# A change to a kernel

A Trainium2 kernel in raw Bass. Each change is traced through the code before it is run; then its result is given, and at the end why.

## The inputs

From the reference program:

~~~python
kernel_name = 'mk_audio_tower_d1_tok_audfeat512_r4_428c8b'
~~~

The reference program's inputs, by name, type and shape:

~~~text
x: float32 [16, 512, 128]
L0_tok_W0: float32 [128, 1024]
L0_tok_b0: float32 [128]
L0_tok_pos0: float32 [1, 127, 128]
L0_tok_W1: float32 [128, 2048]
L0_tok_b1: float32 [128]
L0_tok_pos1: float32 [1, 63, 128]
L0_tok_W2: float32 [128, 4096]
L0_tok_b2: float32 [128]
L0_tok_pos2: float32 [1, 31, 128]
L0_tok_scale_emb: float32 [3, 128]
L0_attn_w_qkv: float32 [384, 128]
L0_attn_w_agg: float32 [128, 128]
L0_attn_b_agg: float32 [128]
L0_ffn_expert_weights: float32 [1024, 2]
L0_ffn_expert_indices: int32 [1024, 2]
L0_ffn_w1: float32 [8, 128, 512]
L0_ffn_w2: float32 [8, 512, 128]
~~~

## The kernel

This version passes the check below. Parts that the changes do not touch are left out, as marked.

~~~python
from contextlib import ExitStack
import concourse.bass as bass
from concourse import mybir
F32 = mybir.dt.float32
F32R = mybir.dt.float32r
I32 = mybir.dt.int32
U32 = mybir.dt.uint32
ALU = mybir.AluOpType
ACT = mybir.ActivationFunctionType
AX_X = mybir.AxisListType.X
P = 128
BATCH, CTX = 16, 512
PATCHES = (8, 16, 32)
N_SCALE = tuple((CTX - p) // (p // 2) + 1 for p in PATCHES)
N_AT = (0, N_SCALE[0], N_SCALE[0] + N_SCALE[1])
N = sum(N_SCALE)
N0, N1 = P, N - P
TILE_N = (N0, N1)
NE = N + 1
NB = -(-N // 32)
TAPS = sum(PATCHES)
TAP_AT = (0, PATCHES[0], PATCHES[0] + PATCHES[1])
GROUP = 8
GROUPS = BATCH // GROUP
HEADS, DH = 8, 16
HALF = HEADS // 2
EPS = 1e-5
PHASES = 4
T_FFN, TOP_K, EXPERTS, FFN = 1024, 2, 8, 512
FC = FFN // P
N_TILES = T_FFN * TOP_K // P + EXPERTS - 1
FFN_B = -(-T_FFN // N)
FJ = 2 * FFN_B
COLS = FJ * TOP_K
def ffn_rows(b, t):
    return max(0, min(TILE_N[t], T_FFN - N * b - P * t))
# ... lines 37 to 39 left out
ROW = 132
# ... lines 41 to 47 left out
assert TILES_BEFORE[-1] == N_TILES
WT_PARTS = ((0, 4), (4, 8), (8, 16), (16, 24), (24, 32), (32, 40), (40, 48), (48, 56))
X_SUBS = (2, 2)
X_PARTS = (tuple((0, 0, 128 * m, 128 * m + 128) for m in range(4))
           + tuple((g, sub, 256 * m, 256 * m + 256) for g, sub in ((0, 1), (1, 0), (1, 1)) for m in range(2)))
def short(g, b0):
    return (0, g, ((0, 63, b0, 4), (63, 64, b0, 4))), (1, g, ((0, 63, b0, 4),))
UNITS = (*short(0, 0), (2, 0, ((0, 31, 0, 8),)), *short(0, 4), *short(1, 0), (2, 1, ((0, 31, 0, 8),)), *short(1, 4))
FIRST = 3
UNIT_AT = {0: 0, 1: 127, 2: 190}
PLAN = {-2: (0, 28, 0, 0, 0), -1: (4, 8, 0, 2, 6), 0: (18, 8, 0, 10, 12), 1: (4, 10, 0, 14, 20), 2: (4, 10, 0, 14, 20),
        3: (4, 10, 0, 14, 20), 4: (4, 10, 0, 14, 20), 5: (4, 10, 0, 14, 20), 6: (4, 10, 0, 14, 20)}
KEEP = {}
C_IDENT, C_TRI, C_ONES, C_IOTA = 0, P, 2 * P, 3 * P
C_THR = C_IOTA + COLS * EXPERTS
C_LT = C_THR + P
C_TILE = C_LT + 64
# ... lines 65 to 72 stand in the diff
    scale, g, pieces = UNITS[u]
    return [(u, k, i, c) for i in range(len(pieces)) for k in range(3) for c in range(PATCHES[scale])]
LEFT = [s for u in range(FIRST, len(UNITS)) for s in steps_of(u)]
def unit_ends():
    ends, at = {}, 0
    for c in sorted(PLAN):
        for half in range(2):
            much = sum(PLAN[c][2:] if half else PLAN[c][:2])
            for s in LEFT[at:at + much]:
                if s == steps_of(s[0])[-1]:
                    assert s is LEFT[at + much - 1], (c, half, s)
                    ends[(c, half)] = s[0]
            at += much
    assert at == len(LEFT), (at, len(LEFT))
    return ends
UNIT_ENDS = unit_ends()
def units_for(b):
    return 1 + max(u for u, (scale, g, pieces) in enumerate(UNITS)
                   if any(GROUP * g + p[2] <= b < GROUP * g + p[2] + p[3] for p in pieces))
def x_parts_for(scale, g, piece):
    first, n, b0, nb = piece
    end = (first + n - 1) * (PATCHES[scale] // 2) + PATCHES[scale]
    size = GROUP // X_SUBS[g]
    subs = range(b0 // size, (b0 + nb - 1) // size + 1)
    return 1 + max(m for m, (gg, sub, lo, hi) in enumerate(X_PARTS) if gg == g and sub in subs and lo < end)
def build(nc, x0, x1, wt, pos, bias, wqkv, wagg, bagg, consts, ew, ei, w1, w2, z0, out):
    with ExitStack() as ctx:
        def sb(name, shape, dt=F32):
            return ctx.enter_context(nc.sbuf_tensor(name, shape, dt))
        def sem(name):
            return ctx.enter_context(nc.semaphore(name))
        x_of = (x0, x1)
        bias_sb = sb("bias_sb", [P, 6])
        comb = sb("comb", [P, N])
        wqkv_sb = sb("wqkv_sb", [P, 5, P])
# ... lines 108 to 114 stand in the diff
        hb = sb("hb", [P, 4, 2, P])
        stats = sb("stats", [P, 2, 6])
        mv = sb("mv", [P, 2, 2])
        var_eps = sb("var_eps", [P, 2])
        rstd = sb("rstd", [P, 2])
        eps_t = sb("eps_t", [P, 2])
# ... lines 121 to 132 stand in the diff
        o_tok = sb("o_tok", [P, 2, NB, 32])
        rden = sb("rden", [P, 2, NB])
        o_sb = sb("o_sb", [P, NB, 2, DH])
        o_T = sb("o_T", [P, NB * 32])
        h1 = sb("h1", [P, 2, 2, P])
        h1k = sb("h1k", [P, FFN_B, 2, P])
        ew_sb = sb("ew_sb", [P, FJ, TOP_K])
        idx_u = sb("idx_u", [P, N_TILES], U32)
        counts = sb("counts", [P, 2, COLS, EXPERTS])
        ei_sb = sb("ei_sb", [P, FJ, TOP_K], I32)
        ei_f = sb("ei_f", [P, COLS])
        onehot = sb("onehot", [P, COLS, EXPERTS])
        ahead = [sb(f"ahead{i}", [P, 16 + COLS, EXPERTS]) for i in range(2)]
        rank = sb("rank", [P, COLS, EXPERTS])
        cmp_t = sb("cmp_t", [P, EXPERTS, 16])
        tiles_e = sb("tiles_e", [P, EXPERTS])
        lt_t = sb("lt_t", [P, EXPERTS, EXPERTS])
# ... lines 150 to 152 left out
        slot_f = sb("slot_f", [P, COLS])
        slot_u = sb("slot_u", [P, COLS], U32)
# ... lines 155 to 188 left out
        s_ps = ctx.enter_context(nc.psum_tensor("s_ps", [P, 4, 512], F32))
        m_ps = ctx.enter_context(nc.psum_tensor("m_ps", [P, 3, 512], F32))
        e_ps = ctx.enter_context(nc.psum_tensor("e_ps", [P, 512], F32))
        z_dram = nc.dram_tensor("z_slots", (N_TILES * P, ROW), F32, kind="Internal").ap()
        y_dram = nc.dram_tensor("y_rows", (T_FFN * TOP_K + N_TILES * P, P), F32, kind="Internal").ap()
        ident = c_sb[:, C_IDENT:C_IDENT + P]
        consts_in, small_in = sem("consts_in"), sem("small_in")
        wqkv_in, agg_in = sem("wqkv_in"), sem("agg_in")
        idx_in, ew_in = sem("idx_in"), sem("ew_in")
        x_in = [sem(f"x_in{m}") for m in range(len(X_PARTS))]
        wt_in = [sem(f"wt_in{s}") for s in range(len(WT_PARTS))]
        w1_in, w2_in = sem("w1_in"), sem("w2_in")
        zero_set, z_cleared = sem("zero_set"), sem("z_cleared")
        pads_set, psum_set = sem("pads_set"), sem("psum_set")
        consts_r = sem("consts_r")
        comb_ready = sem("comb_ready")
        w_hi_ready, w_lo_ready = sem("w_hi_ready"), sem("w_lo_ready")
        x_hi_ready, x_lo_ready = sem("x_hi_ready"), sem("x_lo_ready")
        tok_done, hT_ready = sem("tok_done"), sem("hT_ready")
        h_turned, h_ready = sem("h_turned"), sem("h_ready")
        stats_ready, mv_ready = sem("stats_ready"), sem("mv_ready")
        eps_added, rstd_ready, hb_ready = sem("eps_added"), sem("rstd_ready"), sem("hb_ready")
        z_ready, z_turned, zT_ready = sem("z_ready"), sem("z_turned"), sem("zT_ready")
# ... lines 212 to 219 stand in the diff
        agg_done, h1_ready = sem("agg_done"), sem("h1_ready")
        stored = [sem(f"stored{i}") for i in range(2)]
        route = sem("route")
        onehot_ready, counted, counts_ready, routed = (
            sem("onehot_ready"), sem("counted"), sem("counts_ready"), sem("routed"))
        stats2_ready, mv2_ready = sem("stats2_ready"), sem("mv2_ready")
        eps2_added, rstd2_ready, z2_ready = sem("eps2_added"), sem("rstd2_ready"), sem("z2_ready")
        z2_twice, idx_ready = sem("z2_twice"), sem("idx_ready")
        y_in = [sem(f"y_in{t}") for t in range(2)]
        scattered = [sem(f"scattered{i}") for i in range(2)]
        zs_in, zs_turned, zsT_ready = sem("zs_in"), sem("zs_turned"), sem("zsT_ready")
        w1_ready, w2_ready, hid_done, hidT_ready = sem("w1_ready"), sem("w2_ready"), sem("hid_done"), sem("hidT_ready")
        y_done, y_ready = sem("y_done"), sem("y_ready")
        y_out = [sem(f"y_out{i}") for i in range(2)]
        combined, final_out = sem("combined"), sem("final_out")
        block = ctx.enter_context(nc.Block())
        @block.sync
        def _(sp):
# ... lines 238 to 240 left out
            def load_x(m):
                g, sub, lo, hi = X_PARTS[m]
                ms = slice(lo // PHASES, hi // PHASES)
# ... lines 244 to 261 left out
            sp.dma_start(c_sb[:], consts).then_inc(consts_in, 16)
# ... lines 263 to 274 left out
            def store_h1(b):
                sp.wait_ge(h1_ready, b + 1)
                sp.dma_start(out[b][0:N0, :], h1[:, b % 2, 0, :]).then_inc(stored[b % 2], 16)
                sp.dma_start(out[b][N0:N, :], h1[0:N1, b % 2, 1, :]).then_inc(stored[b % 2], 16)
# ... lines 279 to 285 left out
            def load_y():
# ... lines 287 to 289 left out
                whole = (FFN_B - 1) * N
                for t in range(2):
                    last = ffn_rows(FFN_B - 1, t)
                    g = g_sb[:, FFN_B * t:FFN_B * (t + 1)].rearrange("p b k d -> p b (k d)")
                    for lo, hi in SPANS[t]:
                        sp.dma_start(g[lo:hi, 0:FFN_B - 1],
                                     y[0:whole].rearrange("(b n) d -> n b d", n=N)[P * t + lo:P * t + hi]
# ... lines 297 to 310 left out
                if c == BATCH - 1:
                    load_y()
                if c == BATCH:
                    for t in range(2):
                        sp.wait_ge(combined, FFN_B * TOP_K * (t + 1))
                        for lo, hi in SPANS[t]:
                            sp.dma_start(out[0:FFN_B].rearrange("b n d -> n b d")[P * t + lo:P * t + hi],
                                         h1k[lo:hi, :, t, :]).then_inc(final_out, 16)
                if c > FFN_B:
                    store_h1(c - 1)
            sp.wait_ge(final_out, 16 * sum(len(spans) for spans in SPANS))
            for i in range(2):
                sp.wait_ge(stored[i], 32 * len([b for b in range(FFN_B, BATCH) if b % 2 == i]))
        @block.gpsimd
        def _(pool):
            g = nc.gpsimd
# ... lines 327 to 333 stand in the diff
            g.memset(o_raw[:], 1.0)
            g.memset(v_aug[:], 0.0).then_inc(pads_set, 1)
            pool.wait_ge(pads_set, 1)
            g.memset(v_aug[:, :, :, :, DH:DH + 1], 1.0).then_inc(pads_set, 1)
            def stage1(b):
                if b == 0:
                    pool.wait_ge(agg_in, 32)
                pool.wait_ge(mv_ready, b * 2 + 2)
                g.tensor_tensor(var_eps[:], mv[:, :, 1], eps_t[:], ALU.add).then_inc(eps_added, 1)
                pool.wait_ge(eps_added, b + 1)
                g.tensor_tensor(rstd[:], var_eps[:], mhalf_t[:], ALU.pow).then_inc(rstd_ready, 1)
                pool.wait_ge(z_ready, b * 2 + 2)
                if b > 3:
                    pool.wait_ge(h1_ready, b - 3)
                g.tensor_tensor(hb[:, b % 4], h_sb[:], bagg_sb[:].unsqueeze(1).to_broadcast([P, 2, P]),
                                ALU.add).then_inc(hb_ready, 1)
            def ffn_rstd(b):
                pool.wait_ge(mv2_ready, 2 * b + 2)
                g.tensor_tensor(var_eps2[:], mv2[:, :, 1], eps_t[:], ALU.add).then_inc(eps2_added, 1)
                pool.wait_ge(eps2_added, b + 1)
                g.tensor_tensor(rstd2[:], var_eps2[:], mhalf_t[:], ALU.pow).then_inc(rstd2_ready, 1)
            def two_rows(b):
# ... lines 356 to 361 left out
                ids = c_sb[:, C_IDS:C_IDS + COLS].rearrange("p (t b k) -> p t b k", t=2, k=TOP_K)
# ... lines 363 to 369 left out
            def first_scores(b, blk):
                pool.wait_ge(s1_done, 2 * b + blk + 1)
            def second_scores(b, blk):
                pool.wait_ge(s2_done, 2 * b + blk + 1)
# ... lines 374 to 441 left out
                if 0 <= b < FFN_B and paced:
                    second_scores(c, 1)
                    scatter(b, 1, 0)
                if 0 <= c - 1 < FFN_B:
                    ffn_rstd(c - 1)
        @block.scalar
        def _(act):
            s = nc.scalar
            def h_copy(b):
                act.wait_ge(h_turned, b + 1)
                if b:
                    act.wait_ge(hb_ready, b)
                    act.wait_ge(z_ready, 2 * b)
                s.copy(h_sb[:], m_ps[:, 1, 0:2 * P].rearrange("p (t d) -> p t d", t=2)).then_inc(h_ready, 1)
            def zT_copy(b):
                act.wait_ge(z_turned, b + 1)
# ... lines 458 to 469 stand in the diff
                for f in range(2):
                    s.activation(probs[0:n, blk, 2 * f:2 * f + 2].rearrange("p t u n -> p t (u n)"),
                                 s_ps[0:n, 2 * f:2 * f + 2, 0:2 * NE], ACT.Exp,
                                 scale=DH ** -0.5).then_inc(probs_ready, 1)
            def o_raw_copy(b):
                act.wait_ge(pv_done, b + 1)
                if b:
                    act.wait_ge(o_tok_ready, b)
                s.copy(o_raw[:].rearrange("p r j i -> p r (j i)")[:, :, 0:N],
                       m_ps[:, 0, 0:2 * N].rearrange("p (r n) -> p r n", r=2)).then_inc(o_raw_ready, 1)
            def gelu(n, i):
                if not (0 <= n < ROUNDS and i < ROUND_TILES[n]):
                    return
                act.wait_ge(hid_done, TILES_BEFORE[n] + i + 1)
                s.activation(hidT[:, i].rearrange("p c s -> p (c s)"), e_ps[:] if i % 2 else m_ps[:, 1, :],
                             ACT.Gelu).then_inc(hidT_ready, 1)
            def load_table(func):
                s.activation(warm[func][:], c_sb[:, C_SGN:C_SGN + 1], func)
            def hi_w(n):
                lo, hi = WT_PARTS[n]
                act.wait_ge(wt_in[n], 16)
                s.copy(w_hi[:, lo:hi], w_raw[:, lo:hi]).then_inc(w_hi_ready, 1)
            def hi_x(m):
                g, sub, lo, hi = X_PARTS[m]
                act.wait_ge(x_in[m], 16)
                ms = slice(lo // PHASES, hi // PHASES)
                s.copy(x_hi[g][:, sub, :, ms], x_raw[g][:, sub, :, ms]).then_inc(x_hi_ready, 1)
            def counts_copy():
                act.wait_ge(counted, 2)
                s.copy(counts[:].rearrange("p a c e -> p (a c e)"),
                       s_ps[:, 3, 0:2 * COLS * EXPERTS]).then_inc(counts_ready, 1)
# ... lines 501 to 552 left out
        def _(dve):
            v = nc.vector
            v.memset(m_ps[:], 0.0).then_inc(psum_set, 1)
            def hT_evac(u):
                scale, g, pieces = UNITS[u]
                bank = s_ps[:, u] if u < FIRST else e_ps
                dve.wait_ge(tok_done, u + 1)
                at = 0
                for i, (first, n, b0, nb) in enumerate(pieces):
                    a = UNIT_AT[scale] + first
# ... lines 563 to 566 left out
                    ins = v.tensor_tensor(
                        hT[:, g, b0:b0 + nb, a:a + n].rearrange("p (s b) n -> p s b n", s=subs), ps,
                        comb[:, a:a + n].unsqueeze(1).unsqueeze(1).to_broadcast([P, subs, nb // subs, n]),
                        ALU.add)
                ins.then_inc(hT_ready, 1)
            def lo_w(n):
                lo, hi = WT_PARTS[n]
                dve.wait_ge(w_hi_ready, n + 1)
                v.tensor_tensor(w_lo[:, lo:hi], w_raw[:, lo:hi], w_hi[:, lo:hi].bitcast(F32),
                                ALU.subtract).then_inc(w_lo_ready, 1)
            def lo_x(m):
                g, sub, lo, hi = X_PARTS[m]
                dve.wait_ge(x_hi_ready, m + 1)
                ms = slice(lo // PHASES, hi // PHASES)
                v.tensor_tensor(x_lo[g][:, sub, :, ms], x_raw[g][:, sub, :, ms],
                                x_hi[g][:, sub, :, ms].bitcast(F32), ALU.subtract).then_inc(x_lo_ready, 1)
            steps = [0]
            def link(ins):
                steps[0] += 1
                ins.then_inc(route, 1)
                dve.wait_ge(route, steps[0])
# ... lines 588 to 594 stand in the diff
                    cs = comb[:, N_AT[i]:N_AT[i] + N_SCALE[i]]
                    v.tensor_scalar(cs, cs, bias_sb[:, i:i + 1], bias_sb[:, 3 + i:4 + i], ALU.add,
                                    ALU.add).then_inc(comb_ready, 1)
                for a in ahead:
                    v.memset(a[:, 0:16, :], 0.0).then_inc(comb_ready, 1)
                dve.wait_ge(comb_ready, 5)
            def route_onehot():
                dve.wait_ge(idx_in, 16)
                link(v.tensor_copy(ei_f[:], ei_sb[:].rearrange("p j k -> p (j k)")))
                v.tensor_tensor(onehot[:], ei_f[:].unsqueeze(2).to_broadcast([P, COLS, EXPERTS]),
                                c_sb[:, C_IOTA:C_IOTA + COLS * EXPERTS].rearrange("p (c e) -> p c e", e=EXPERTS),
                                ALU.is_equal).then_inc(onehot_ready, 1)
            def route_ahead():
                dve.wait_ge(counts_ready, 1)
                link(v.tensor_copy(ahead[0][:, 16:], counts[:, 0]))
                at = 0
                for d in (1, 2, 4, 8, 16):
                    link(v.tensor_tensor(ahead[1 - at][:, 16:], ahead[at][:, 16:],
                                         ahead[at][:, 16 - d:16 + COLS - d], ALU.add))
                    at = 1 - at
            def route_tiles():
                total = ahead[1][:, 15 + COLS, :]
                link(v.tensor_tensor(cmp_t[:], total.unsqueeze(2).to_broadcast([P, EXPERTS, 16]),
                                     c_sb[:, C_THR:C_THR + P].rearrange("p (e m) -> p e m", m=16), ALU.is_gt))
                link(v.tensor_reduce(tiles_e[:], cmp_t[:], AX_X, ALU.add))
                link(v.tensor_tensor(lt_t[:], tiles_e[:].unsqueeze(1).to_broadcast([P, EXPERTS, EXPERTS]),
                                     c_sb[:, C_LT:C_LT + 64].rearrange("p (e f) -> p e f", f=EXPERTS), ALU.mult))
                link(v.tensor_reduce(base_e[:], lt_t[:], AX_X, ALU.add))
                link(v.tensor_tensor(end_e[:], base_e[:], tiles_e[:], ALU.add))
                link(v.tensor_scalar(base_s[:], base_e[:], float(P), None, ALU.mult))
            def route_slots():
                link(v.tensor_tensor(rank[:], ahead[1][:, 15:15 + COLS, :], counts[:, 1], ALU.add))
                link(v.tensor_tensor(rank[:], rank[:], base_s[:].unsqueeze(1).to_broadcast([P, COLS, EXPERTS]), ALU.add))
                v.tensor_tensor(te_t[:], end_e[:].unsqueeze(1).to_broadcast([P, N_TILES, EXPERTS]),
                                c_sb[:, C_TILE:C_TILE + N_TILES * EXPERTS].rearrange("p (i e) -> p i e", e=EXPERTS),
                                ALU.is_le)
                link(v.tensor_tensor(rank[:], rank[:], onehot[:], ALU.mult))
                v.tensor_reduce(te_f[:], te_t[:], AX_X, ALU.add)
                link(v.tensor_reduce(slot_f[:], rank[:], AX_X, ALU.add))
                v.tensor_copy(slot_u[:], slot_f[:])
                v.tensor_scalar(te_i[:], te_f[:], float(EXPERTS - 1), None, ALU.min).then_inc(routed, 1)
            def ln_stats(b):
                dve.wait_ge(h_ready, b + 1)
                for t in range(2):
                    v.bn_stats(stats[:, t, :], h_sb[:, t, :]).then_inc(stats_ready, 1)
                dve.wait_ge(stats_ready, b * 2 + 2)
                for t in range(2):
                    v.bn_aggr(mv[:, t, :], stats[:, t, :]).then_inc(mv_ready, 1)
            def ln_z(b):
                dve.wait_ge(rstd_ready, b + 1)
                for t in range(2):
                    v.tensor_scalar(z_sb[:, t, :], h_sb[:, t, :], mv[:, t, 0:1], rstd[:, t:t + 1],
# ... lines 647 to 660 stand in the diff
                    dve.wait_ge(pads_set, 2)
                v.tensor_copy(v_aug[:, b % 2, :, :, 0:DH],
                              m_ps[:, 0, 0:2 * P].rearrange("p (t h d) -> p t h d", t=2, h=HEADS)).then_inc(v_ready, 1)
            def maxima(b, blk):
                n = TILE_N[blk]
# ... lines 666 to 676 stand in the diff
                            o_raw[:].rearrange("p r j i -> p (r j i)")).then_inc(o_tok_ready, 1)
            def norm(b):
                dve.wait_ge(o_tok_ready, b + 1)
                v.reciprocal(rden[:], o_tok[:, :, :, DH]).then_inc(rden_ready, 1)
                dve.wait_ge(rden_ready, b + 1)
                v.tensor_tensor(o_sb[:].rearrange("p j r d -> p r j d"), o_tok[:, :, :, 0:DH],
                                rden[:].unsqueeze(3).to_broadcast([P, 2, NB, DH]), ALU.mult).then_inc(o_ready, 1)
                dve.wait_ge(o_ready, b + 1)
                if b:
                    dve.wait_ge(agg_done, b)
                v.transpose(o_T[:], o_sb[:].rearrange("p j r d -> p (j r d)")).then_inc(oT_ready, 1)
            def residual(b):
                dve.wait_ge(agg_done, b + 1)
                dve.wait_ge(hb_ready, b + 1)
                if b < FFN_B:
                    dst = h1k[:, b]
                else:
                    dst = h1[:, b % 2]
                    if b - 2 >= FFN_B:
                        dve.wait_ge(stored[b % 2], 32 * ((b - FFN_B) // 2))
                v.tensor_tensor(dst, m_ps[:, 2, 0:2 * P].rearrange("p (t d) -> p t d", t=2),
                                hb[:, b % 4], ALU.add).then_inc(h1_ready, 1)
# ... lines 699 to 705 left out
            def ffn_z(b):
# ... lines 707 to 709 left out
                for t in range(2):
                    v.tensor_scalar(z2[:, b % 2, t, 0, 0:P], h1k[:, b, t, :], mv2[:, t, 0:1], rstd2[:, t:t + 1],
                                    ALU.subtract, ALU.mult).then_inc(z2_ready, 1)
            def combine(t):
                dve.wait_ge(ew_in, 16)
                dve.wait_ge(y_in[t], 16 * (len(SPANS[t]) + 1))
                for k in range(TOP_K):
                    for b in range(FFN_B):
# ... lines 718 to 720 left out
                        v.scalar_tensor_tensor(out=h1k[0:n, b, t, :], in0=g_sb[0:n, j, k, :],
                                               scalar=ew_sb[0:n, j, k:k + 1], in1=h1k[0:n, b, t, :],
                                               op0=ALU.mult, op1=ALU.add).then_inc(combined, 1)
# ... lines 724 to 759 left out
            for c in range(-2, BATCH + 1):
                n = c - E0
                if (c - 1, 1) in UNIT_ENDS:
                    hT_evac(UNIT_ENDS[(c - 1, 1)])
                y_evac(n - 1)
                if 0 <= c < BATCH:
                    maxima(c, 0)
                if c == 0:
                    v_copy(0)
                    lo_x(7)
                if 0 <= c - 2 < FFN_B:
                    ffn_z(c - 2)
                if n == 0:
                    zsT_evac(0)
                if 0 <= c < BATCH:
                    maxima(c, 1)
                if c == BATCH:
                    combine(0)
# ... lines 778 to 784 stand in the diff
                    zsT_evac(n + 1)
                if c - 1 >= 0:
                    norm(c - 1)
                if 0 <= c + 1 < BATCH:
                    q_low(c + 1)
                if c + 2 < BATCH:
                    ln_stats(c + 2)
# ... lines 792 to 797 stand in the diff
                if c == -2:
                    route_tiles()
                    lo_x(6)
                if 0 < c + 1 < BATCH:
                    v_copy(c + 1)
                if c == 1:
                    lo_x(8)
                if c == 2:
                    lo_x(9)
                if c == BATCH:
                    combine(1)
                if c - 1 >= 0:
                    residual(c - 1)
                if 0 <= c - 1 < FFN_B:
                    ffn_stats(c - 1)
        @block.tensor
        def _(pe):
            def tok(u, k, i, c):
                scale, g, pieces = UNITS[u]
                part = [n for n, (lo, hi) in enumerate(WT_PARTS) if lo == TAP_AT[scale] + c]
                if part and k == 0:
                    pe.wait_ge(w_hi_ready, part[0] + 1)
                if part and k == 2:
                    pe.wait_ge(w_lo_ready, part[0] + 1)
                first, n, b0, nb = pieces[i]
                st, t = PATCHES[scale] // 2, TAP_AT[scale] + c
# ... lines 824 to 829 left out
                bank = s_ps[:, u] if u < FIRST else e_ps
                ms = slice(m0, m0 + (n - 1) * step + 1, step)
                if subs == 1:
                    dst = bank[:, at:at + n * nb].rearrange("p (n b) -> p n b", n=n)
                    src = x_part[:, s0, c % PHASES, ms, :]
                else:
                    dst = bank[:, at:at + n * nb].rearrange("p (s n b) -> p s n b", s=subs, n=n)
                    src = x_part[:, s0:s0 + subs, c % PHASES, ms, :]
                mm = pe.matmul(dst, w_part[:, t, :], src,
                               start=(k == 0 and c == 0), stop=(k == 2 and c == PATCHES[scale] - 1))
                if (u, k, i, c) == steps_of(u)[-1]:
                    mm.then_inc(tok_done, 1)
            def tok_waits(u, k, i):
                scale, g, pieces = UNITS[u]
                if k == 0:
                    if i == 0 and u > FIRST:
                        pe.wait_ge(hT_ready, u)
                    pe.wait_ge(x_hi_ready, x_parts_for(scale, g, pieces[i]))
                elif k == 1:
                    pe.wait_ge(x_lo_ready, x_parts_for(scale, g, pieces[i]))
# ... lines 850 to 861 left out
            def h_turn(b):
                pe.wait_ge(hT_ready, units_for(b))
                if b >= 2:
                    pe.wait_ge(k_ready, b - 1)
# ... lines 866 to 869 left out
                pe.transpose(m_ps[:, 1, 0:P], h[:, 0:N0], ident)
                pe.transpose(m_ps[0:N1, 1, P:2 * P], h[:, N0:N], ident).then_inc(h_turned, 1)
            def z_turn(b):
# ... lines 873 to 875 left out
                pe.transpose(m_ps[:, 2, 0:N0], z_sb[:, 0, :], ident)
                pe.transpose(m_ps[:, 2, N0:N], z_sb[0:N1, 1, :], ident[0:N1, 0:N1]).then_inc(z_turned, 1)
            def project_q(b):
                pe.wait_ge(zT_ready, b + 1)
                if b >= 2:
                    pe.wait_ge(o_raw_ready, b - 1)
                elif b == 1:
                    pe.wait_ge(v_ready, 1)
                for u in range(2):
                    mm = pe.matmul(m_ps[:, 0, u * N:(u + 1) * N], wqkv_sb[:, u, :], zT[:], start=True, stop=True)
                mm.then_inc(q_done, 1)
            def project_k(b):
                if b + 1 < BATCH:
                    pe.wait_ge(h_ready, b + 2)
                else:
                    pe.wait_ge(hidT_ready, N_TILES - 1)
                for u in range(2):
                    mm = pe.matmul(m_ps[:, 1, u * N:(u + 1) * N], wqkv_sb[:, 2 + u, :], zT[:], start=True, stop=True)
                mm.then_inc(k_done, 1)
            def project_v(b):
                pe.wait_ge(q_ready, b + 1)
# ... lines 897 to 906 stand in the diff
            def s1(b, blk):
# ... lines 908 to 913 stand in the diff
                        pe.wait_ge(hT_ready, FIRST)
# ... lines 915 to 924 stand in the diff
                if b + 1 < BATCH:
                    pe.wait_ge(zT_ready, b + 2)
                else:
                    pe.wait_ge(h1_ready, b - 1)
                for blk in range(2):
                    n = TILE_N[blk]
                    w = P if blk == 0 else NE - P
# ... lines 932 to 954 stand in the diff
                pe.wait_ge(v_ready, min(b + 2, BATCH))
                for r in range(2):
                    bank = m_ps[:, 0, r * N:(r + 1) * N]
                    for blk in range(2):
                        n = TILE_N[blk]
                        for t in range(HALF):
                            mm = pe.matmul(bank[32 * t:32 * t + 32, :], v_aug[0:n, b % 2, blk, HALF * r + t, :],
                                           probs[0:n, blk, t, r, 0:N], start=(blk == 0), stop=(blk == 1))
                mm.then_inc(pv_done, 1)
# ... lines 964 to 970 stand in the diff
                pe.matmul(m_ps[0:N1, 2, P:2 * P], o_T[:, N0:N], wagg_sb[:], start=True,
                          stop=True).then_inc(agg_done, 1)
            def zs_turn(n):
                if not 0 <= n < ROUNDS:
                    return
                pe.wait_ge(zs_in, 16 * (n + 1))
                if n:
                    pe.wait_ge(hidT_ready, TILES_BEFORE[n - 1] + 2)
                else:
                    pe.wait_ge(hT_ready, len(UNITS))
                    pe.wait_ge(w2_in, 16)
                for i in range(ROUND_TILES[n]):
                    mm = pe.transpose(e_ps[:, i * P:(i + 1) * P], zs[:, i, 0:P], ident)
                mm.then_inc(zs_turned, 1)
            def hidden(n, i):
                if not (0 <= n < ROUNDS and i < ROUND_TILES[n]):
# ... lines 987 to 989 left out
                if i == 0:
                    pe.wait_ge(k_ready, min(E0 + n + 1, BATCH))
# ... lines 992 to 996 left out
                for c in range(FC):
                    mm = pe.matmul((e_ps if i % 2 else m_ps[:, 1])[:, c * P:(c + 1) * P],
                                   w1_now[:, i, c * P:(c + 1) * P], zsT[:, i, :], start=True, stop=True)
                mm.then_inc(hid_done, 1)
            def down(n, lo, hi):
                if not 0 <= n < ROUNDS:
                    return
                for i in range(lo, min(hi, ROUND_TILES[n])):
# ... lines 1005 to 1008 left out
                    for c in range(FC):
                        mm = pe.matmul(e_ps[:, i * P:(i + 1) * P], hidT[:, i, c, :],
                                       w2_now[:, i, c, :],
                                       start=(c == 0), stop=(c == FC - 1))
                    if i == ROUND_TILES[n] - 1:
                        mm.then_inc(y_done, 1)
            pe.wait_ge(zero_set, 1)
            for _ in range(16):
                pe.matmul(e_ps[:, 0:P], zero[:], zero[:], start=True, stop=True)
            for u in range(FIRST):
                for s in steps_of(u):
                    if s[3] == 0:
                        tok_waits(*s[0:3])
                        if u == 2 and s[1:3] == (2, 0):
                            pe.wait_ge(consts_in, 16)
                            pe.wait_ge(onehot_ready, 1)
                            oh, cols = onehot[:].rearrange("p c e -> p (c e)"), COLS * EXPERTS
                            for i, at in enumerate((C_ONES, C_TRI)):
# ... lines 1027 to 1033 stand in the diff
            for c in range(-2, BATCH + 1):
                n = c - E0
                here, ahead1, ahead2, behind = 0 <= c < BATCH, 0 <= c + 1 < BATCH, c + 2 < BATCH, c - 1 >= 0
                p1, p2, pm, p3, p4 = PLAN.get(c, (0, 0, 0, 0, 0))
                k1, k2, k3, k4 = KEEP.get(c, (0, 0, 0, 0))
                free = (y_ready, ROUNDS) if c > E0 else (hT_ready, len(UNITS))
                if here:
                    s1(c, 0)
                if ahead1:
                    z_turn(c + 1)
                if n > 0:
                    hidden(n, 0)
                if n == 0:
                    zs_turn(0)
                if behind:
                    pv(c - 1)
                tok_some(p1)
                keep(k1, *free)
                if here:
                    s1(c, 1)
                if n == 0:
                    hidden(n, 0)
                hidden(n, 1)
                hidden(n, 2)
                if ahead1:
                    project_q(c + 1)
                hidden(n, 3)
                if ahead2:
                    h_turn(c + 2)
                tok_some(p2)
                keep(k2, *free)
                if here:
                    place_max(c)
                if n >= 0:
# ... lines 1068 to 1083 stand in the diff
                    project_v(c + 1)
                down(n, 2, ROUND)
                tok_some(p4)
                keep(k4, *free)
def constants(np):
    c = np.zeros((P, C_END), np.float32)
    c[:, C_IDENT:C_IDENT + P] = np.eye(P)
    c[:, C_TRI:C_TRI + P] = np.triu(np.ones((P, P)), 1)
    c[:, C_ONES:C_ONES + P] = 1.0
    c[:, C_IOTA:C_IOTA + COLS * EXPERTS] = np.tile(np.arange(EXPERTS), COLS)
    c[:, C_THR:C_THR + P] = np.tile(np.arange(16) * P, EXPERTS)
    c[:, C_LT:C_LT + 64] = np.tril(np.ones((EXPERTS, EXPERTS)), -1).reshape(-1)
    c[:, C_TILE:C_TILE + N_TILES * EXPERTS] = np.repeat(np.arange(N_TILES), EXPERTS)
    lower = np.arange(P) % 32 >= DH
    c[:, C_SGN] = np.where(lower, -1.0, 1.0)
    c[:, C_LOW] = np.where(lower, 1.0, 0.0)
    for b, t in FFN_TILES:
# ... lines 1101 to 1109 stand in the diff
    for b, t in FFN_TILES:
        n, at = ffn_rows(b, t), N * b + P * t
        out[0:n, table(b, t)] = a[at:at + n]
    return out
def free_slots(np):
    rows = np.zeros((N_TILES * P, ROW), np.float32)
    rows[:, ID] = T_FFN * TOP_K + np.arange(N_TILES * P)
    return rows
def kernel(**inputs):
    import numpy as np
    import concourse.bacc as bacc
    from concourse.bass_utils import run_bass_kernel_spmd
    a = {k: np.asarray(v) for k, v in inputs.items()}
    xt = a["x"].transpose(2, 0, 1).reshape(P, GROUPS, GROUP, CTX)
    qkv = a["L0_attn_w_qkv"].T.reshape(P, 3, HEADS, DH)
    twice = np.repeat(qkv[:, 0:2].reshape(P, 2, 2, HALF, 1, DH), 2, axis=4).reshape(P, 4, P)
    arrays = {
        **{f"x{g}": xt[:, g].reshape(P, X_SUBS[g], GROUP // X_SUBS[g], CTX // PHASES, PHASES).transpose(0, 1, 4, 3, 2)
           for g in range(GROUPS)},
        "wt": np.concatenate([a[f"L0_tok_W{i}"].reshape(P, p, P).transpose(2, 1, 0)
                              for i, p in enumerate(PATCHES)], axis=1),
        "pos": np.concatenate([a[f"L0_tok_pos{i}"][0] for i in range(3)], axis=0).T,
        "bias": np.stack([a[f"L0_tok_b{i}"] for i in range(3)]
                         + [a["L0_tok_scale_emb"][i] for i in range(3)], axis=1),
        "wqkv": np.concatenate([twice, qkv[:, 2].reshape(P, 1, P)], axis=1),
        "wagg": a["L0_attn_w_agg"].T.reshape(2, HALF, DH, P).transpose(1, 0, 2, 3).reshape(P, P),
        "bagg": np.broadcast_to(a["L0_attn_b_agg"][None, :], (P, P)),
        "consts": constants(np),
        "ew": by_table(np, a["L0_ffn_expert_weights"], 0),
        "ei": by_table(np, a["L0_ffn_expert_indices"], EXPERTS),
        "w1": a["L0_ffn_w1"],
        "w2": a["L0_ffn_w2"],
        "z0": free_slots(np),
    }
    arrays = {k: np.ascontiguousarray(v) for k, v in arrays.items()}
    nc = bacc.Bacc("TRN2", target_bir_lowering=False, num_devices=1)
    aps = [nc.dram_tensor(k, v.shape, mybir.dt.from_np(v.dtype), kind="ExternalInput").ap() for k, v in arrays.items()]
    out = nc.dram_tensor("out", (BATCH, N, P), F32, kind="ExternalOutput").ap()
# ... lines 1148 to 1150 left out
~~~

## The check

Each version is built for the chip and then run in the instruction-level simulator with its race detector on. The run must end, and the outputs must be finite and agree with the reference within bounds. A version can fail by a data race, a semaphore race, a deadlock, NaN or inf, wrong values, a read of memory that it has not written, or a refusal by the build. The simulator fills memory that was never written with NaN and refuses most reads of bytes that still belong to an earlier tile.

## Change 1, to the kernel above

~~~diff
--- before.py
+++ after.py
@@ -65,8 +65,9 @@
 C_SGN = C_TILE + N_TILES * EXPERTS
 C_LOW = C_SGN + 1
 C_IDS = C_LOW + 1
-C_SEL = C_IDS + COLS
-C_END = C_SEL + 2 * P
+C_UNIT = C_IDS + COLS
+C_UP = C_UNIT + 2
+C_END = C_UP + 1
 def piece_cols(piece):
     return piece[1] * piece[3]
 def steps_of(u):
@@ -108,7 +109,6 @@
         wagg_sb = sb("wagg_sb", [P, P])
         bagg_sb = sb("bagg_sb", [P, P])
         c_sb = sb("c_sb", [P, C_END])
-        sel_r = sb("sel_r", [P, 2, P], F32R)
         ident_r = sb("ident_r", [P, P], F32R)
         hT = sb("hT", [P, GROUPS, GROUP, N])
         h_sb = sb("h_sb", [P, 2, P])
@@ -121,12 +121,12 @@
         mhalf_t = sb("mhalf_t", [P, 2])
         z_sb = sb("z_sb", [P, 2, P])
         zT = sb("zT", [P, N])
-        q_a = sb("q_a", [P, 2, 2, NE], F32R)
-        k_hi = sb("k_hi", [P, 2, 2, NE], F32R)
-        k_lo = sb("k_lo", [P, 2, 2, NE], F32R)
+        q_hi = sb("q_hi", [P, 2, 2, NE], F32R)
+        q_lo = sb("q_lo", [P, 2, 2, NE], F32R)
+        k_a = sb("k_a", [P, 2, 2, NE], F32R)
+        k_b = sb("k_b", [P, 2, 2, NE], F32R)
         v_aug = sb("v_aug", [P, 2, 2, HEADS, 32])
         nmax = sb("nmax", [P, 2, HALF, 32], F32R)
-        nmaxT = sb("nmaxT", [P, NE], F32R)
         probs = sb("probs", [P, 2, HALF, 2, NE])
         o_raw = sb("o_raw", [P, 2, NB, 32])
         warm = {ACT.Exp: sb("warm_exp", [P, 1]), ACT.Gelu: sb("warm_gelu", [P, 1])}
@@ -212,8 +212,9 @@
         q_done, k_done, v_done = sem("q_done"), sem("k_done"), sem("v_done")
         q_hi_ready, q_ready = sem("q_hi_ready"), sem("q_ready")
         k_hi_ready, k_ready, v_ready = sem("k_hi_ready"), sem("k_ready"), sem("v_ready")
+        k_b_ready = sem("k_b_ready")
         s1_done, max_ready = sem("s1_done"), sem("max_ready")
-        max_placed, nmaxT_ready = sem("max_placed"), sem("nmaxT_ready")
+        max_placed, max_in = sem("max_placed"), sem("max_in")
         s2_done, probs_ready = sem("s2_done"), sem("probs_ready")
         pv_done, o_raw_ready, o_tok_ready = sem("pv_done"), sem("o_raw_ready"), sem("o_tok_ready")
         rden_ready, o_ready, oT_ready = sem("rden_ready"), sem("o_ready"), sem("oT_ready")
@@ -327,7 +328,7 @@
             g.memset(zero[:], 0.0).then_inc(zero_set, 1)
             g.memset(eps_t[:], EPS)
             g.memset(mhalf_t[:], -0.5)
-            for part in (q_a, k_hi, k_lo):
+            for part in (q_hi, q_lo, k_a, k_b):
                 g.memset(part[:, :, :, N:NE].bitcast(F32), 0.0)
             g.memset(nmax[:].bitcast(F32), 0.0)
             g.memset(z2[:], 0.0)
@@ -458,12 +459,12 @@
                 s.copy(zT[:], m_ps[:, 2, 0:N]).then_inc(zT_ready, 1)
             def q_high(b):
                 act.wait_ge(q_done, b + 1)
-                s.activation(q_a[:, b % 2, :, 0:N], m_ps[:, 0, 0:2 * N].rearrange("p (u n) -> p u n", u=2),
-                             ACT.Copy, scale=c_sb[:, C_SGN:C_SGN + 1]).then_inc(q_hi_ready, 1)
+                s.copy(q_hi[:, b % 2, :, 0:N],
+                       m_ps[:, 0, 0:2 * N].rearrange("p (u n) -> p u n", u=2)).then_inc(q_hi_ready, 1)
             def k_high(b):
                 act.wait_ge(k_done, b + 1)
-                s.copy(k_hi[:, b % 2, :, 0:N],
-                       m_ps[:, 1, 0:2 * N].rearrange("p (u n) -> p u n", u=2)).then_inc(k_hi_ready, 1)
+                s.activation(k_a[:, b % 2, :, 0:N], m_ps[:, 1, 0:2 * N].rearrange("p (u n) -> p u n", u=2),
+                             ACT.Copy, scale=c_sb[:, C_SGN:C_SGN + 1]).then_inc(k_hi_ready, 1)
             def exps(b, blk):
                 n = TILE_N[blk]
                 act.wait_ge(s2_done, 2 * b + blk + 1)
@@ -588,7 +589,6 @@
             def prepare_consts():
                 dve.wait_ge(consts_in, 16)
                 v.tensor_copy(ident_r[:], ident).then_inc(consts_r, 1)
-                v.tensor_copy(sel_r[:].rearrange("p u n -> p (u n)"), c_sb[:, C_SEL:C_END]).then_inc(consts_r, 1)
             def prepare_comb():
                 dve.wait_ge(small_in, 32)
                 for i in range(3):
@@ -647,14 +647,21 @@
                                     ALU.subtract, ALU.mult).then_inc(z_ready, 1)
             def q_low(b):
                 dve.wait_ge(q_hi_ready, b + 1)
-                v.scalar_tensor_tensor(out=q_a[:, b % 2, :, 0:N],
-                                       in0=m_ps[:, 0, 0:2 * N].rearrange("p (u n) -> p u n", u=2),
-                                       scalar=c_sb[:, C_LOW:C_LOW + 1], in1=q_a[:, b % 2, :, 0:N].bitcast(F32),
-                                       op0=ALU.mult, op1=ALU.add).then_inc(q_ready, 1)
+                v.tensor_tensor(q_lo[:, b % 2, :, 0:N], m_ps[:, 0, 0:2 * N].rearrange("p (u n) -> p u n", u=2),
+                                q_hi[:, b % 2, :, 0:N].bitcast(F32), ALU.subtract).then_inc(q_ready, 1)
+            def k_unit(b):
+                dve.wait_ge(k_done, b + 1)
+                v.scalar_tensor_tensor(out=k_b[:, b % 2, :, 0:N],
+                                       in0=m_ps[:, 1, 0:2 * N].rearrange("p (u n) -> p u n", u=2),
+                                       scalar=c_sb[:, C_UP:C_UP + 1],
+                                       in1=c_sb[:, C_UNIT:C_UNIT + 2].unsqueeze(2).to_broadcast([P, 2, N]),
+                                       op0=ALU.mult, op1=ALU.add).then_inc(k_b_ready, 1)
             def k_low(b):
                 dve.wait_ge(k_hi_ready, b + 1)
-                v.tensor_tensor(k_lo[:, b % 2, :, 0:N], m_ps[:, 1, 0:2 * N].rearrange("p (u n) -> p u n", u=2),
-                                k_hi[:, b % 2, :, 0:N].bitcast(F32), ALU.subtract).then_inc(k_ready, 1)
+                v.scalar_tensor_tensor(out=k_a[:, b % 2, :, 0:N],
+                                       in0=m_ps[:, 1, 0:2 * N].rearrange("p (u n) -> p u n", u=2),
+                                       scalar=c_sb[:, C_LOW:C_LOW + 1], in1=k_a[:, b % 2, :, 0:N].bitcast(F32),
+                                       op0=ALU.mult, op1=ALU.add).then_inc(k_ready, 1)
             def v_copy(b):
                 dve.wait_ge(v_done, b + 1)
                 if b < 2:
@@ -666,11 +673,14 @@
                 dve.wait_ge(s1_done, 2 * b + blk + 1)
                 for f in range(2):
                     src = s_ps[0:n, 2 * f:2 * f + 2, 0:2 * NE].rearrange("p t (u n) -> p t u n", u=2)[:, :, :, 0:N]
-                    v.tensor_reduce(nmax[0:n, blk, 2 * f:2 * f + 2, 0:2], src, AX_X, ALU.max,
+                    v.tensor_reduce(nmax[0:n, blk, 2 * f:2 * f + 2, DH:DH + 2], src, AX_X, ALU.max,
                                     negate=True).then_inc(max_ready, 1)
-            def nmaxT_copy(b):
+            def take_max(b):
                 dve.wait_ge(max_placed, b + 1)
-                v.tensor_copy(nmaxT[:], m_ps[:, 2, 0:NE]).then_inc(nmaxT_ready, 1)
+                v.scalar_tensor_tensor(out=q_lo[:, b % 2, :, 0:N], in0=q_lo[:, b % 2, :, 0:N].bitcast(F32),
+                                       scalar=c_sb[:, C_UP:C_UP + 1],
+                                       in1=m_ps[:, 2, 0:N].unsqueeze(1).to_broadcast([P, 2, N]),
+                                       op0=ALU.mult, op1=ALU.add).then_inc(max_in, 1)
             def turn(b):
                 dve.wait_ge(o_raw_ready, b + 1)
                 v.transpose(o_tok[:].rearrange("p r j i -> p (r j i)"),
@@ -778,7 +788,7 @@
                 if c - 1 >= 0:
                     turn(c - 1)
                 if 0 <= c < BATCH:
-                    nmaxT_copy(c)
+                    take_max(c)
                 if (c, 0) in UNIT_ENDS:
                     hT_evac(UNIT_ENDS[(c, 0)])
                 if n >= 0:
@@ -792,6 +802,7 @@
                 if c == 0:
                     route_slots()
                 if 0 <= c + 1 < BATCH:
+                    k_unit(c + 1)
                     k_low(c + 1)
                 if c + 2 < BATCH:
                     ln_z(c + 2)
@@ -897,10 +908,10 @@
                 pe.matmul(m_ps[:, 0, 0:P], zT[:, 0:N0], wqkv_sb[:, 4, :], start=True, stop=True)
                 pe.matmul(m_ps[0:N1, 0, P:2 * P], zT[:, N0:N], wqkv_sb[:, 4, :], start=True,
                           stop=True).then_inc(v_done, 1)
-            def four(dst, a, b, blk, u, start, stop):
+            def four(dst, a, b, blk, u, start, stop, rows=32):
                 n = TILE_N[blk]
                 for t in range(HALF):
-                    rs = slice(32 * t, 32 * t + 32)
+                    rs = slice(32 * t, 32 * t + rows)
                     mm = pe.matmul(dst[0:n, t, u * NE:(u + 1) * NE], a[rs, u, P * blk:P * blk + n],
                                    b[rs, u, :], start=start, stop=stop)
                 return mm
@@ -908,6 +919,7 @@
                 if blk == 0:
                     pe.wait_ge(q_ready, b + 1)
                     pe.wait_ge(k_ready, b + 1)
+                    pe.wait_ge(k_b_ready, b + 1)
                     if b:
                         pe.wait_ge(probs_ready, 4 * b)
                     else:
@@ -915,10 +927,9 @@
                         pe.wait_ge(counts_ready, 1)
                 else:
                     pe.wait_ge(max_ready, 4 * b + 2)
-                q, kh, kl = q_a[:, b % 2], k_hi[:, b % 2], k_lo[:, b % 2]
                 for u in range(2):
-                    four(s_ps, q, kh, blk, u, True, False)
-                    mm = four(s_ps, q, kl, blk, u, False, True)
+                    four(s_ps, q_hi[:, b % 2], k_a[:, b % 2], blk, u, True, False)
+                    mm = four(s_ps, q_lo[:, b % 2], k_b[:, b % 2], blk, u, False, True, DH)
                 mm.then_inc(s1_done, 1)
             def place_max(b):
                 pe.wait_ge(max_ready, b * 4 + 4)
@@ -932,23 +943,16 @@
                     mm = pe.matmul(m_ps[:, 2, P * blk:P * blk + w], nmax[0:n, blk].rearrange("p t r -> p (t r)"),
                                    ident_r[0:n, 0:w], start=True, stop=True)
                 mm.then_inc(max_placed, 1)
-            def s2_products(b, blk):
-                q, kh, kl = q_a[:, b % 2], k_hi[:, b % 2], k_lo[:, b % 2]
+            def s2(b, blk):
                 if blk == 0:
                     pe.wait_ge(max_ready, 4 * b + 4)
                 else:
                     pe.wait_ge(probs_ready, 4 * b + 2)
                 for u in range(2):
-                    four(s_ps, kh, q, blk, u, u == 0, False)
-                    four(s_ps, kl, q, blk, u, False, False)
-            def s2_maxima(b, blk):
-                n = TILE_N[blk]
-                pe.wait_ge(nmaxT_ready, b + 1)
+                    four(s_ps, k_a[:, b % 2], q_hi[:, b % 2], blk, u, u == 0, False)
+                pe.wait_ge(max_in, b + 1)
                 for u in range(2):
-                    for t in range(HALF):
-                        rs = slice(32 * t, 32 * t + 32)
-                        mm = pe.matmul(s_ps[0:n, t, u * NE:(u + 1) * NE], sel_r[rs, u, 0:n], nmaxT[rs, :],
-                                       start=False, stop=(u == 1))
+                    mm = four(s_ps, k_b[:, b % 2], q_lo[:, b % 2], blk, u, False, u == 1)
                 mm.then_inc(s2_done, 1)
             def pv(b):
                 pe.wait_ge(probs_ready, b * 4 + 4)
@@ -964,7 +968,7 @@
             def aggregate(b):
                 pe.wait_ge(oT_ready, b + 1)
                 if b + 1 < BATCH:
-                    pe.wait_ge(nmaxT_ready, b + 2)
+                    pe.wait_ge(max_in, b + 2)
                 else:
                     pe.wait_ge(h1_ready, b)
                 pe.matmul(m_ps[:, 2, 0:P], o_T[:, 0:N0], wagg_sb[:], start=True, stop=True)
@@ -1027,7 +1031,7 @@
                                 pe.matmul(s_ps[:, 3, i * cols:(i + 1) * cols], c_sb[:, at:at + P], oh,
                                           start=True, stop=True).then_inc(counted, 1)
                     tok(*s)
-            pe.wait_ge(consts_r, 2)
+            pe.wait_ge(consts_r, 1)
             pe.wait_ge(psum_set, 1)
             pe.wait_ge(wqkv_in, 16)
             pe.wait_ge(agg_in, 32)
@@ -1068,16 +1072,14 @@
                     zs_turn(n + 1)
                 tok_some(pm)
                 if here:
-                    s2_products(c, 0)
-                    s2_maxima(c, 0)
+                    s2(c, 0)
                 if ahead1:
                     project_k(c + 1)
                 tok_some(p3)
                 keep(k3, *free)
                 down(n, 0, 2)
                 if here:
-                    s2_products(c, 1)
-                    s2_maxima(c, 1)
+                    s2(c, 1)
                 if behind:
                     aggregate(c - 1)
                 if ahead1:
@@ -1101,9 +1103,10 @@
         token = N * b + P * t + np.arange(P)
         for k in range(TOP_K):
             c[:, C_IDS + table(b, t) * TOP_K + k] = token * TOP_K + k
+    c[:, C_UP] = np.where(lower, 0.0, 1.0)
     for t in range(HALF):
         for u in range(2):
-            c[32 * t + u, C_SEL + P * u:C_SEL + P * (u + 1)] = 1.0
+            c[32 * t + DH + u, C_UNIT + u] = 1.0
     return c
 def by_table(np, a, rest):
     out = np.full((P, FJ, TOP_K), rest, a.dtype)
~~~

### Trace

1. The diff, in order.
- Constants: `C_SEL` (2·128 columns) goes. `C_UNIT` (2 columns) and `C_UP` (1) come, and `C_END` shrinks.
- `sel_r` and `nmaxT` go. `q_a`, `k_hi`, `k_lo` become `q_hi`, `q_lo`, `k_a`, `k_b`, each [P,2,2,222].
- `k_b_ready` is new, and `nmaxT_ready` becomes `max_in`.
- Pool memsets the pad column of four buffers.
- ScalarE: `q_high` becomes a plain copy from bank m_ps[0], and `k_high` scales by `C_SGN` from bank m_ps[1].
- VectorE: `q_low` subtracts, `k_unit` is new (reads m_ps[1], writes `k_b`), and `k_low` folds into `k_a`. `maxima` writes at `DH:DH+2`, and `take_max` updates `q_lo` from m_ps[2].
- TensorE: `four` takes `rows`. `s1` uses 16 rows for its second product, `s2` merges two functions, `aggregate` waits on `max_in`, and `consts_r` is awaited at 1.
- Host: `C_UP` and the unit entries are filled.

2. Sizes. The token counts are 127, 63 and 31, so N = 221, NE = 222 and N1 = 93. A split buffer is 2·2·222·4 = 3552 bytes per partition. The change is +3552 − 888 (`nmaxT`) − 1024 (`sel_r`) − 253·4 (`c_sb`) = +628 bytes. The full total cannot be formed because allocations are left out, and the growth is small.

3. Do the algebra and the halves agree? The host repeats each 16-wide q and k group twice, so rows 0..15 and 16..31 of each 32-row group hold the same numbers. `q_hi` is rounded q in both halves. `k_a` starts as +k_hi above and −k_hi below. `k_low` then adds k·`C_LOW`, giving k_hi above and k − k_hi below. Thus `q_hi`·`k_a` over 32 rows is q_hi·(k_hi + k_lo). `q_lo` times `k_b` over rows 0..15 is q_lo·k, since `C_UP` is 1 there and the unit entries are 0. The sum is q·k, with only small rounding.

4. Does the maximum reach the right row? `c[32 * t + DH + u, C_UNIT + u] = 1.0` puts 1 in row 16+u of `k_b[:, u]`. `nmax` columns 16 and 17 carry u = 0 and 1, so `place_max` leaves them on partitions 32t+16 and 32t+17. The other columns were memset to 0. `take_max` leaves rows 0..15 as q_lo + 0 and rows 16..31 as 0·q_lo + m_ps[2]. For u = 0 the product picks row 16, for u = 1 row 17. In `s1`, the second product stops at row 16 of each group, so nothing extra enters. The values match.

5. Accumulation bits in `s2`. For bank t, u = 0 has `start` true and clears the whole 2 KiB bank. u = 1 columns 222..443 then overwrite on clear bits. The `k_b` products follow with start False and add. `s1` opens u = 1 with start only after u = 0 has finished. By the Trainium skill (PSUM) the cleared bits hurt only a group still open, so neither order loses a sum.

6. Is `q_lo` rewritten while read? `take_max(b)` waits `max_placed` ≥ b+1. `place_max` waits `max_ready` ≥ 4b+4, which needs both `s1` blocks done. For b = 0 that is 4 increments (2 blocks × 2 halves); for b = 15 it is 64. `s2` reads `q_lo` only after `max_in` ≥ b+1. Slot reuse: `q_low(b)` waits `q_hi_ready`, hence `q_done(b)`, a matmul issued after `s2(b-2,1)`; the TensorE page states that matmuls complete in program order. `k_unit(b)` and `k_high(b)` wait `k_done(b)`, also behind `s2(b-2,1)`. These close.

7. Pads and first reads. Pool's memsets of all four pads precede `stage1(0)`, whose `rstd_ready` leads to z, zT, the projections and then `s1(0)`. The `nmax` zeros follow the same path. `k_b` columns 0..220 are covered by `k_b_ready` ≥ b+1. `c_sb` is awaited on VectorE through `consts_in` in `prepare_consts`. `consts_r` now has one increment and a wait of 1.

8. Bank 2 release. `aggregate(b)` for b < 15 waits `max_in` ≥ b+2, so `take_max(b+1)` has read the bank. For b = 15 it waits `h1_ready` ≥ 15, from `residual(14)`, placed after `take_max(15)` on VectorE's FIFO. `z_turn`'s waits are left out; the diff alters none of them.

9. Deadlock? VectorE trip c runs `take_max(c)`, later `k_unit(c+1)`. TensorE runs `place_max(c)`, `s2(c,0)`, `project_k(c+1)`. `s2(c,0)` needs `take_max(c)`, which lies ahead of `k_unit(c+1)`. At c = −1 there is no `s2`, and `project_k(0)` feeds `k_unit(0)`. At c = 15 there is no `k_unit`. There is no cycle.

10. Operand legality. `k_unit` takes one PSUM tensor (`m_ps[:, 1]`) and one SBUF broadcast. `take_max` takes SBUF `q_lo` and one PSUM broadcast. All start at partition 0. K = 16 matmuls start at 0, 32, 64 and 96. All outputs consumed by the products are F32R.

11. Who else touches m_ps[1] while `k_unit` reads it? VectorE has `dve.wait_ge(k_done, b + 1)` and then reads `m_ps[:, 1, 0:2 * N]`. ScalarE has `act.wait_ge(k_done, b + 1)` in `k_high` and reads the same columns. Both gates open at the same increment. Could an earlier wait order them? The new call stands before `k_low(c + 1)`, so `dve.wait_ge(k_hi_ready, b + 1)` comes after `k_unit`, too late. `k_high` waits on nothing that `k_unit` signals; `k_b_ready` is awaited only by `s1`. For b = 0, `k_done` = 1 releases both; for b = 7, 8; for b = 15, 16. Each read covers 442 elements over all 128 partitions, so all four quadrants of one bank are hit.

12. Does a read against a read matter? The Trainium skill (PSUM) says that ScalarE and VectorE reading the same bank and quadrant at once raise `PSUM_COLLISION`, reads against reads included, and that the readers mostly get wrong data. Before the change only `k_low` read this bank from VectorE, behind `k_hi_ready`. `q_low` keeps that order on bank 0. The new pair has lost it.

13. Weighing. Algebra, slot reuse, pads and semaphore counts close. The remaining fault is the unordered pair `k_high` / `k_unit` on bank m_ps[1], present in all 16 batches. It needs no bad value to be reported, so it would be met before any output comparison. The doubt is whether the detector counts two reads of one bank as a conflict; if it does not, the version should pass. The forecast is a PSUM bank conflict.

Verdict before the run: it fails with a data race (chance of passing: 45 in 100).

### Result

The version failed with a data race.

~~~text
PsumBankConflict: PSUM bank conflict (core 0): Activation READ(m_ps) and the earlier DVE READ(m_ps) both use PSUM bank 5, partitions 0-31, and nothing orders them: the earlier instruction is DVE instruction #52 and engine Activation is only synchronized with DVE instructions through #39.
Prior Instruction I-1784 : DVE TensorScalarPtr wait:S[k_done]>=1 out=[dt.float32r@k_b_set:[[888, 128], [222, 2], [1, 221]]] in=[dt.float32@m_ps_set+512:[[1536, 128], [1, 442]], dt.float32@c_sb_set+944:[[945, 128], [1, 1]], dt.float32@c_sb_set+942:[[945, 128], [1, 2], [0, 221]]] op0=AluOpType.mult reverse0=False op1=AluOpType.add reverse1=False apply_transpose=False is_tensor_scalar_addr=False is_scalar_tensor_tensor=True is_tensor_tensor_scan=False negate_second_output=False  update:S[k_b_ready]++1
Current Instruction I-1332 : ACT Activation wait:S[k_done]>=1 out=[dt.float32r@k_a_set:[[888, 128], [222, 2], [1, 221]]] in=[dt.float32@m_ps_set+512:[[1536, 128], [1, 442]], 0, dt.float32@c_sb_set+920:[[945, 128], [1, 1]], 0] func=ActivationFunctionType.Copy  update:S[k_hi_ready]++1
~~~

## Trying a fix

Steps 11 and 12 found it. DVE #52 (I-1784) is `k_unit(0)` and Activation I-1332 is `k_high(0)`: both carry `S[k_done]>=1` and read m_ps at +512, bank 5. Activation sees DVE only through #39. One reader must wait for the other, with both reads still finished before `k_ready` frees the bank.

~~~diff
--- before.py
+++ after.py
@@ -651,5 +651,5 @@
                                 q_hi[:, b % 2, :, 0:N].bitcast(F32), ALU.subtract).then_inc(q_ready, 1)
             def k_unit(b):
-                dve.wait_ge(k_done, b + 1)
+                dve.wait_ge(k_hi_ready, b + 1)
                 v.scalar_tensor_tensor(out=k_b[:, b % 2, :, 0:N],
                                        in0=m_ps[:, 1, 0:2 * N].rearrange("p (u n) -> p u n", u=2),
~~~

`k_hi_ready` at b+1 follows `k_high(b)`, which itself waited for `k_done`, so `k_unit` reads the product after ScalarE has finished. `k_unit` stays ahead of `k_low`, so `k_ready` still covers both VectorE reads before TensorE rewrites the bank. `k_low` already waits at the same count directly afterwards, so no cycle is added. What remains is a second fault that the early stop hid, perhaps in values or in lines left out. Chance of passing: 88 in 100.

The patched version passed the check.

The pass confirms that the order `k_high`, `k_unit`, `k_low` satisfies the check; the patched version was not run on a chip. The patch cures the fault and keeps the whole change. It gives up only the chance for `k_unit` to start before `k_high` ends, and `k_low` already waited at that count. No printed line shows the same slip elsewhere: `q_low` waits on `q_hi_ready`.

## Why change 1 failed

The rule is the one cited in step 12, and the message agrees with it: two engines on one PSUM bank and quadrant with nothing to order them conflict, reads against reads included. A shared wait on `k_done` orders each reader after TensorE, and neither after the other. Before the change `dve.wait_ge(k_hi_ready, b + 1)` in `k_low` protected the bank. A chip would be harmed if the reads overlap (not run).

The trace in hindsight. The forecast was right. Step 11 decided it: it set the two `k_done` waits side by side and saw that `k_low`'s wait on `k_hi_ready` comes after `k_unit`. Step 12 supplied the rule. The recount gives the same figures: +628 bytes, 4 increments of `max_ready` per batch, 442 elements per read, and 15 for the last `h1_ready` wait in `aggregate`.

The doubt left open in step 13, whether the detector counts two reads of one bank, is settled: the message names READ against READ. Steps 7 and 8 lean partly on left-out lines, the call of `prepare_consts` and the waits in `z_turn`. The patched version keeps all the rest of the change and passed, which supports the closures in steps 3 to 10.

To carry over. When a change adds an access to a PSUM bank and quadrant that another engine also uses, a read beside a read included, check that waits order one access after the other has completed, directly or through a chain. A shared wait on the matmul's semaphore does not order the two readers against each other.
